# A change to a kernel

A Trainium2 kernel in Tile for eight cores. Each change is traced through the code before it is run; then its result is given, and at the end why.

## The inputs

From the reference program:

~~~python
kernel_name = 'mk_seq_postln_d1_jaxref_r8_d7400a'
~~~

The reference program's inputs, by name, type and shape, before any split over the cores:

~~~text
L0_attn_x: bfloat16 [4, 512, 128]
L0_attn_qkv_w: bfloat16 [384, 128]
L0_attn_qkv_b: bfloat16 [384]
L0_attn_fc_w: bfloat16 [128, 128]
L0_attn_fc_b: bfloat16 [128]
L0_ffn_w1_w: bfloat16 [512, 128]
L0_ffn_w1_s: bfloat16 [512]
L0_ffn_w2_w: bfloat16 [512, 128]
L0_ffn_w2_s: bfloat16 [512]
L0_ffn_h1_w: bfloat16 [512, 512]
L0_ffn_h1_s: bfloat16 [512]
L0_ffn_h2_w: bfloat16 [512, 512]
L0_ffn_h2_s: bfloat16 [512]
L0_ffn_w3_w: bfloat16 [128, 512]
L0_ffn_w3_s: bfloat16 [128]
~~~

## The kernel

This version passes the check below.

~~~python
import contextlib
import math
import concourse.bass as bass
import concourse.tile as tile
from concourse import mybir
from concourse.libnrt import ArmIdentity
from concourse.kernels.custom_comms.operand import get_peer_info
AF = mybir.ActivationFunctionType
OP = mybir.AluOpType
AX = mybir.AxisListType
ENG = mybir.EngineType
F32 = mybir.dt.float32
BF = mybir.dt.bfloat16
SCALE = 8 ** -0.5
EPS = 1e-5
SHIFT = 70.0 / SCALE
ARMS = 128
def input_shard_spec():
    return {"L0_attn_x": (("core_a", "core_b"), None, None)}
def _rank_addr(arm, r):
    want = arm.logical - arm.logical % 8 + r
    for k in range(ARMS):
        a = ArmIdentity(k, n=ARMS)
        if a.logical == want and a.pa.rid == arm.pa.rid:
            return a.pa
    raise ValueError(want)
def kernel(tc, ins, outs):
    nc = tc.nc
    out = outs[0]
    with tc.sbuf_pool(name="cst", bufs=1) as cst, tc.sbuf_pool(name="wrk", bufs=2) as wrk, \
            tc.sbuf_pool(name="pp", bufs=3) as pp, \
            tc.psum_pool(name="ps", bufs=2) as ps:
        order = {ENG.PE, ENG.Activation, ENG.DVE, ENG.Pool, ENG.SP}
        k = _Kernel(tc, nc, ins, cst, wrk, ps, pp)
        with tc.manual_schedule(engines=order):
            k.start()
        with contextlib.ExitStack() as spool:
            k.pss = spool.enter_context(tc.psum_pool(name="pss", bufs=2))
            with tc.manual_schedule(engines=order):
                k.front()
            with tc.manual_schedule(engines={ENG.Activation}):
                k.attend()
                spool.close()
                nc.gpsimd.memset(k.every[:], 0.0)
                with tc.collective(replica_groups=[list(range(8))], shared_outs=[k.every[:]], sems=1) as cc, \
                        tc.psum_pool(name="pst", bufs=4, reuse_waits="tile") as k.pst:
                    k.cc = cc
                    k.tail()
        o2 = out[:, :, :].rearrange("b (r p t) e -> p (b r) t e", r=2, p=128)
        nc.sync.dma_start(out=o2, in_=k.every[:])
class _Kernel:
    def __init__(self, tc, nc, ins, cst, wrk, ps, pp):
        self.tc, self.nc, self.ins, self.cst, self.wrk, self.ps, self.pp = tc, nc, ins, cst, wrk, ps, pp
    def c(self, shape, name, dt=BF):
        return self.cst.tile(shape, dt, name=name)
    def ld(self, eng, shape, name, src):
        t = self.c(shape, name)
        eng.dma_start(out=t[:], in_=src)
        return t
    def start(self):
        nc, ins, g, v = self.nc, self.ins, self.nc.gpsimd, self.nc.vector
        self.hb = nc.tensor.partition_id() % 2
        x = ins["L0_attn_x"]
        self.xk = self.ld(nc.sync, [128, 2, 2, 128], "xk", x[0, :, :].rearrange("(h p t) d -> p h t d", h=2, p=128))
        self.wn = self.ld(nc.scalar, [128, 3, 128], "wn", ins["L0_attn_qkv_w"][:, :].rearrange("(c p) d -> p c d", p=128))
        nc.scalar.preload_act_table_set("natural_log_exp_and_others")
        col = lambda n: ins[n].rearrange("(p o) -> p o", p=128)
        wv4 = lambda n: ins[n][:, :].rearrange("(p c) d -> p c d", c=4)
        self.brow0 = self.ld(nc.sync, [1, 384], "brow0", ins["L0_attn_qkv_b"].rearrange("(o e) -> o e", o=1))
        self.wsrc, self.ssrc = {}, {}
        for n, full in (("1", "w1"), ("2", "w2"), ("h1", "h1"), ("h2", "h2")):
            wide = 512 if n[0] == "h" else 128
            self.ssrc[n] = self.ld(nc.sync, [128, 4], "s" + n, col(f"L0_ffn_{full}_s"))
            self.wsrc[n] = self.ld(nc.sync, [128, 4, wide], "n" + n, wv4(f"L0_ffn_{full}_w"))
        self.ssrc["3"] = self.ld(nc.sync, [128, 1], "s3", col("L0_ffn_w3_s"))
        self.wsrc["3"] = self.ld(nc.sync, [128, 512], "n3", ins["L0_ffn_w3_w"][:, :])
        self.vb = self.c([128, 1], "vb")
        nc.sync.dma_start(out=self.vb[:], in_=ins["L0_attn_qkv_b"].rearrange("(h s j) -> h j s", s=3, j=8)[:, :, 2])
        self.fcw = self.ld(nc.sync, [128, 128], "fcw", ins["L0_attn_fc_w"][:, :])
        self.fcb = self.ld(nc.sync, [128, 1], "fcb", col("L0_attn_fc_b"))
        self.zz = self.c([128, 512], "zz")
        v.memset(self.zz[:], 0.0)
        self.wTp = self.c([128, 2, 8, 32], "wTp")
        v.memset(self.wTp[:], 0.0)
        self.bpad = self.c([1, 8, 32], "bpad")
        v.memset(self.bpad[:], 0.0)
        v.memset(self.bpad[:, :, 16:18], -SHIFT)
        self.one1 = self.c([1, 256], "one1")
        v.memset(self.one1[:], 1.0)
        self.every = self.c([128, 8, 2, 128], "every")
        self.mine = self.c([128, 2, 128], "mine")
        self.ident = ident = self.c([128, 128], "ident")
        g.memset(ident[:], 0.0)
        hm = self.c([128, 4, 2], "hm", F32)
        g.memset(hm[:], 1.0)
        spr = self.c([128, 4, 2], "spr", F32)
        g.memset(spr[:], 0.0)
        self.selN = self.c([128, 4, 32], "selN")
        g.memset(self.selN[:], 0.0)
        g.affine_select(out=ident[:], in_=ident[:], compare_op=OP.not_equal, fill=1.0, base=0,
                        pattern=[[-1, 128]], channel_multiplier=1)
        g.affine_select(out=hm[:], in_=hm[:], compare_op=OP.is_ge, fill=0.0, base=0,
                        pattern=[[-32, 4], [-8, 2]], channel_multiplier=1)
        g.affine_select(out=hm[:], in_=hm[:], compare_op=OP.is_ge, fill=0.0, base=7,
                        pattern=[[32, 4], [8, 2]], channel_multiplier=-1)
        g.affine_select(out=spr[:], in_=spr[:], compare_op=OP.not_equal, fill=1.0, base=-16,
                        pattern=[[-32, 4], [-1, 2]], channel_multiplier=1)
        g.tensor_copy(self.selN[:, :, 16:18], hm[:])
        self.tiny = self.c([128, 1], "tiny", F32)
        g.memset(self.tiny[:], 1e-30)
        self.eps = self.c([128, 1], "eps", F32)
        g.memset(self.eps[:], EPS)
        self.nhalf = self.c([128, 1], "nhalf", F32)
        g.memset(self.nhalf[:], -0.5)
        self.vaug = self.c([128, 4, 16, 9], "vaug")
        g.memset(self.vaug[:, :, :, 8:9], 1.0)
        self.onesd = self.c([128, 128], "onesd")
        g.memset(self.onesd[:], 1.0 / 128)
        hs = self.c([128, 4, 2], "hs", F32)
        v.tensor_tensor(hs[:], hm[:], spr[:], op=OP.add)
        self.mk = self.c([128, 2, 2], "mk", F32)
        v.tensor_reduce(out=self.mk[:].rearrange("p i j -> p (i j)"),
                        in_=hs[:].rearrange("p (r i) j -> p (i j) r", r=2), axis=AX.X, op=OP.add)
        self.kneg = self.c([128, 1], "kneg", F32)
        v.tensor_reduce(out=self.kneg[:], in_=spr[:].rearrange("p g j -> p (g j)"), axis=AX.X, op=OP.add, negate=True)
        self.rb = self.c([128, 1], "rb", F32)
        v.tensor_scalar(self.rb[:], self.kneg[:], 1.0, -200.0, op0=OP.add, op1=OP.mult)
    def dummy(self, k, n=256):
        for _ in range(k):
            self.nc.tensor.matmul(self.dm[:, 0:n], lhsT=self.zz[:, 0:128], rhs=self.zz[:, 0:n], start=True, stop=True)
    def front(self):
        nc, ps, wrk, v, a, pe = self.nc, self.ps, self.wrk, self.nc.vector, self.nc.scalar, self.nc.tensor
        ident, wTp, vaug = self.ident, self.wTp, self.vaug
        self.sp, self.pt, self.o, self.x1T, self.ab, self.on, self.y, self.oT = {}, {}, {}, {}, {}, {}, {}, {}
        self.dm = ps.tile([128, 512], F32, name="dm", tag="o")
        pe.matmul(self.dm[:, 0:256], lhsT=self.zz[:, 0:128], rhs=self.zz[:, bass.ds(self.hb * 256, 256)], start=True, stop=True)
        self.dummy(3)
        xp = ps.tile([128, 512], BF, name="xp", tag="m")
        for i in range(4):
            pe.transpose(xp[:, i * 128:(i + 1) * 128], self.xk[:, i // 2, i % 2, :], ident[:])
        self.xT = xT = self.c([128, 512], "xT")
        v.tensor_copy(xT[:], xp[:])
        wp = ps.tile([128, 384], BF, name="wp", tag="m")
        for i in range(3):
            pe.transpose(wp[:, i * 128:(i + 1) * 128], self.wn[:, i, :], ident[:])
        wpv = wp[:].rearrange("d (h a s j) -> d s h a j", a=2, s=3, j=8)
        v.tensor_copy(wTp[:, 1, :, 0:16].rearrange("d h (a j) -> d h a j", a=2), wpv[:, 1])
        a.copy(wTp[:, 0, :, 0:16].rearrange("d h (a j) -> d h a j", a=2), wpv[:, 0])
        v.tensor_copy(self.bpad[:, :, 0:16].rearrange("o h (a j) -> o h a j", a=2),
                      self.brow0[:].rearrange("o (h a s j) -> o s h a j", a=2, s=3, j=8)[:, 0])
        self.dummy(1)
        wTv = self.c([128, 128], "wTv")
        a.copy(wTv[:].rearrange("d (h j) -> d h j", j=8), wp[:].rearrange("d (h s j) -> d s h j", s=3, j=8)[:, 2])
        kT = self.kT = [self.c([128, 512], f"kT{i}") for i in range(2)]
        qm = self.qm = [[self.c([128, 2, 2, 128], f"qm{i}{t}") for t in range(2)] for i in range(2)]
        selN = self.selN[:].rearrange("p g r -> p (g r)")
        def projk(i, dst):
            pe.matmul(dst, lhsT=wTp[:, 1, 4 * i:4 * i + 4].rearrange("d g r -> d (g r)"), rhs=xT[:], start=True, stop=True)
        def projq(i, dst):
            pe.matmul(dst, lhsT=self.bpad[:, 4 * i:4 * i + 4].rearrange("o g r -> o (g r)"), rhs=self.one1[:], start=True, stop=False)
            pe.matmul(dst, lhsT=wTp[:, 0, 4 * i:4 * i + 4].rearrange("d g r -> d (g r)"),
                      rhs=xT[:, bass.ds(self.hb * 256, 256)], start=False, stop=True)
        def qfin(i, t, src, ct):
            xq = wrk.tile([128, 128], BF, name=f"xq{i}{t}", tag="xq")
            v.tensor_tensor(xq[:], src, ct, op=OP.add)
            for gi in range(2):
                for j in range(2):
                    v.tensor_scalar(qm[i][t][:, gi, j], xq[:], self.mk[:, gi, j:j + 1], None, op0=OP.mult)
        qsq = [self.c([128, 256], f"qsq{i}") for i in range(2)]
        ksq = [self.c([128, 512], f"ksq{i}") for i in range(2)]
        k2 = [self.c([128, 1], f"k2{i}", F32) for i in range(2)]
        kp0 = self.pss.tile([128, 2, 512], F32, name="kp0", tag="s")
        qp0 = ps.tile([128, 256], F32, name="qp0", tag="o")
        projk(0, kp0[:, 0])
        projq(0, qp0[:])
        a.activation(ksq[0][:], kp0[:, 0], AF.Square)
        a.activation(qsq[0][:], qp0[:], AF.Square)
        v.tensor_scalar(kT[0][:], kp0[:, 0], self.kneg[:], None, op0=OP.add)
        kn = ps.tile([128, 512], F32, name="kn0", tag="m")
        pe.matmul(kn[:], lhsT=selN, rhs=ksq[0][:], start=True, stop=True)
        qn0 = ps.tile([128, 256], F32, name="qn0", tag="m")
        pe.matmul(qn0[:], lhsT=selN, rhs=qsq[0][:], start=True, stop=True)
        v.tensor_reduce(out=k2[0][:], in_=kn[:], axis=AX.X, op=OP.max)
        lq = self.c([128, 128], "lq", F32)
        a.activation(lq[:], qn0[:, 0:128], AF.Ln, bias=self.tiny[:], scale=k2[0][:])
        ct = self.c([128, 128], "ct")
        a.activation(ct[:], lq[:], AF.Exp, bias=self.rb[:], scale=0.5)
        self.dummy(9)
        vp = self.pss.tile([128, 2, 512], F32, name="vp", tag="s")
        for kt in range(4):
            pe.matmul(vp[:, 0, kt * 128:(kt + 1) * 128], lhsT=xT[:, kt * 128:(kt + 1) * 128], rhs=wTv[:], start=True, stop=True)
        self.dummy(6)
        qfin(0, 0, qp0[:, 0:128], ct[:])
        self.consts2()
        self.S(0)
        self.dummy(1)
        self.S(1)
        v.tensor_copy(vaug[:, :, :, 0:8], vp[:, 0].rearrange("p (k h j) -> p k h j", k=4, j=8))
        qk = self.c([128, 128], "qk", F32)
        v.tensor_scalar(qk[:], qn0[:, 128:256], k2[0][:], 1e-30, op0=OP.mult, op1=OP.add)
        self.attend = lambda: self._attend(locals_)
        locals_ = dict(qk=qk, k2=k2, qsq=qsq, ksq=ksq, kT=kT, projk=projk, projq=projq, qfin=qfin, qp0=qp0, selN=selN)
    def _attend(self, d):
        nc, ps, wrk, v, a, pe = self.nc, self.ps, self.wrk, self.nc.vector, self.nc.scalar, self.nc.tensor
        qk, k2, qsq, ksq, kT, projk, projq, qfin, qp0, selN = (d[n] for n in "qk k2 qsq ksq kT projk projq qfin qp0 selN".split())
        cr = self.c([128, 128], "cr")
        qk1 = self.c([128, 256], "qk1", F32)
        cr1 = self.c([128, 256], "cr1")
        def guard_t1_ln():
            a.activation(qk[:], qk[:], AF.Ln)
        def guard_t1_act():
            a.activation(cr[:], qk[:], AF.Exp, bias=self.rb[:], scale=0.5)
        def k1():
            self.kp1 = ps.tile([128, 512], F32, name="kp1", tag="m")
            projk(1, self.kp1[:])
            v.tensor_scalar(kT[1][:], self.kp1[:], self.kneg[:], None, op0=OP.add)
            v.tensor_tensor(ksq[1][:], kT[1][:], kT[1][:], op=OP.mult)
        def qf01():
            qfin(0, 1, qp0[:, 128:256], cr[:])
        def q1():
            self.qp1 = ps.tile([128, 256], F32, name="qp1", tag="m")
            projq(1, self.qp1[:])
            v.tensor_copy(self.qs1[:], self.qp1[:])
        self.qs1 = self.c([128, 256], "qs1", F32)
        def q1_act():
            a.activation(qsq[1][:], self.qs1[:], AF.Square)
        def kn1():
            kn_ = ps.tile([128, 512], F32, name="kn1", tag="m")
            pe.matmul(kn_[:], lhsT=selN, rhs=ksq[1][:], start=True, stop=True)
            v.tensor_reduce(out=k2[1][:], in_=kn_[:], axis=AX.X, op=OP.max)
        def qn1():
            qn_ = ps.tile([128, 256], F32, name="qn1", tag="m")
            pe.matmul(qn_[:], lhsT=selN, rhs=qsq[1][:], start=True, stop=True)
            v.tensor_scalar(qk1[:], qn_[:], k2[1][:], 1e-30, op0=OP.mult, op1=OP.add)
        def guard_s1_ln():
            a.activation(qk1[:], qk1[:], AF.Ln)
        def guard_s1_act():
            a.activation(cr1[:], qk1[:], AF.Exp, bias=self.rb[:], scale=0.5)
        def qfin1():
            qfin(1, 0, self.qs1[:, 0:128], cr1[:, 0:128])
            qfin(1, 1, self.qs1[:, 128:256], cr1[:, 128:256])
        h = lambda n, c: (lambda: self.hprep(n, c))
        acts = {0: guard_t1_ln, 1: guard_t1_act, 2: q1_act, 4: guard_s1_ln, 5: guard_s1_act}
        fill = {
            0: [k1], 1: [qf01, q1, lambda: self.w12prep(0)], 2: [kn1, lambda: self.w12prep(1)], 3: [qn1, h("h1", 0)], 4: [h("h1", 1)],
            5: [qfin1, h("h1", 2)], 6: [h("h1", 3)], 7: [h("h2", 0)], 8: [h("h2", 1)], 9: [h("h2", 2)],
            10: [h("h2", 3)], 11: [self.fcprep, self.bprep, lambda: self.norm(0), lambda: self.ypre(0)],
            12: [lambda: self.fc(0), self.w3prep], 13: [lambda: self.ln1(0)], 14: [lambda: self.x1t(0)],
        }
        for n in range(16):
            self.EX(n)
            if n in acts:
                acts[n]()
            if n + 2 < 16:
                self.S(n + 2)
            self.AV(n)
            self.dummy_o(n, 2 if n < 5 else 1)
            for f in fill.get(n, []):
                f()
    def tail(self):
        a = self.nc.scalar
        a.preload_act_table_set("gelu_and_others")
        self.norm(1)
        self.ypre(1)
        self.l12(0)
        self.fc(1)
        g0 = self.glu(0)
        self.ln1(1)
        p0 = self.hl(0, "h1", g0)
        self.x1t(1)
        self.l12(1)
        r0 = self.gelu(0, "h1", p0)
        g1 = self.glu(1)
        p0 = self.hl(0, "h2", r0)
        r0 = self.gelu(0, "h2", p0)
        p1 = self.hl(1, "h1", g1)
        f0 = self.fin(0, r0)
        r1 = self.gelu(1, "h1", p1)
        self.ln2(0, f0)
        p1 = self.hl(1, "h2", r1)
        r1 = self.gelu(1, "h2", p1)
        f1 = self.fin(1, r1)
        self.ln2(1, f1)
        self.send()
    def consts2(self):
        g, s = self.nc.gpsimd, self
        s.cen = s.c([128, 128], "cen")
        g.tensor_scalar(s.cen[:], s.ident[:], 1.0 / 128, None, op0=OP.subtract)
        s.cen2 = s.c([128, 128], "cen2")
        g.tensor_scalar(s.cen2[:], s.cen[:], 2.0, None, op0=OP.mult)
        s.wt, s.ws = {}, {}
        for n, cs, extra in (("1", 4, 1.0), ("2", 4, 0.5), ("h1", 4, 1.0), ("h2", 4, 1.0), ("3", 1, 1.0)):
            f = s.c([128, cs], f"sf{n}", F32)
            g.tensor_copy(f[:], s.ssrc[n][:])
            src = s.wsrc[n]
            w = s.ws[n] = s.c(list(src.shape), f"ws{n}")
            for k in range(cs):
                sl = (slice(None), k) if cs > 1 else (slice(None),)
                g.tensor_scalar(w[sl], src[sl], f[:, k:k + 1], extra, op0=OP.mult, op1=OP.mult)
    chunks = [(t, st, gp, kp) for st in range(2) for t in range(2) for gp in range(2) for kp in range(2)]
    def S(self, n):
        t, st, gi, kp = self.chunks[n]
        sp = self.sp[n] = self.pss.tile([128, 2, 2, 2, 128], F32, name=f"s{n}", tag="s")
        for kk in range(2):
            for b in range(2):
                r = 64 * b
                k0 = (2 * kp + kk) * 128
                self.nc.tensor.matmul(sp[:, b, kk], lhsT=self.kT[st][r:r + 64, k0:k0 + 128],
                                      rhs=self.qm[st][t][r:r + 64, gi], start=True, stop=True)
    def EX(self, n):
        self.pt[n] = self.pp.tile([128, 2, 2, 2, 128], BF, name=f"p{n}", tag="p")
        self.nc.scalar.activation(self.pt[n][:], self.sp[n][:], AF.Exp, scale=SCALE)
    def AV(self, n):
        t, st, gi, kp = self.chunks[n]
        if t not in self.o:
            self.o[t] = self.ps.tile([128, 512], F32, name=f"o{t}", tag="o")
        ov = self.o[t][:, 0:144].rearrange("p (h j) -> p h j", j=9)
        for kk in range(2):
            for b in range(2):
                for j in range(2):
                    h = 8 * st + 2 * (2 * b + gi) + j
                    kt = 2 * kp + kk
                    self.nc.tensor.matmul(ov[:, h], lhsT=self.pt[n][:, b, kk, j], rhs=self.vaug[:, kt, h],
                                          start=(kt == 0 and h == 0), stop=(kt == 3), skip_group_check=True)
    def dummy_o(self, n, k=1):
        t = self.chunks[n][0]
        for _ in range(k):
            self.nc.tensor.matmul(self.o[t][:, 144:512], lhsT=self.zz[:, 0:128], rhs=self.zz[:, 0:368],
                                  start=False, stop=False, skip_group_check=True)
    def fcprep(self):
        nc, ps = self.nc, self.ps
        fp = ps.tile([128, 128], F32, name="fp", tag="m")
        nc.tensor.matmul(fp[:], lhsT=self.fcw[:], rhs=self.cen[:], start=True, stop=True)
        fcT = self.wt["fc"] = self.c([128, 128], "fcT")
        nc.vector.tensor_copy(fcT[:], fp[:])
    def bprep(self):
        nc, ps = self.nc, self.ps
        bp = ps.tile([1, 128], F32, name="bp", tag="m")
        nc.tensor.matmul(bp[:], lhsT=self.vb[:], rhs=self.wt["fc"][:], start=True, stop=False)
        nc.tensor.matmul(bp[:], lhsT=self.fcb[:], rhs=self.cen[:], start=False, stop=True)
        self.brow = self.c([1, 128], "brow")
        nc.vector.tensor_copy(self.brow[:], bp[:])
    def w12prep(self, i):
        nc = self.nc
        if i == 0:
            self.p12 = self.ps.tile([128, 2, 4, 128], BF, name="p12", tag="m")
        for c in range(4):
            nc.tensor.transpose(self.p12[:, i, c], self.ws["12"[i]][:, c, :], self.ident[:])
        if i == 1:
            w = self.wt["12"] = self.c([128, 2, 4, 128], "T12")
            nc.vector.tensor_copy(w[:], self.p12[:])
    def hprep(self, name, c):
        nc = self.nc
        if c == 0:
            self.wt[name] = self.c([128, 4, 4, 128], f"T{name}")
        if c % 2 == 0:
            self.ph = self.ps.tile([128, 4, 2, 128], BF, name=f"p{name}{c}", tag="m")
        sv = self.ws[name][:, c, :].rearrange("o (i k) -> o k i", k=4)
        for k in range(4):
            nc.tensor.transpose(self.ph[:, k, c % 2], sv[:, k], self.ident[:])
        if c % 2 == 1:
            nc.vector.tensor_copy(self.wt[name][:, :, c - 1:c + 1, :], self.ph[:])
    def w3prep(self):
        nc = self.nc
        p = self.ps.tile([128, 4, 128], F32, name="p3", tag="m")
        sv = self.ws["3"][:].rearrange("o (i k) -> o k i", k=4)
        for k in range(4):
            nc.tensor.matmul(p[:, k], lhsT=sv[:, k], rhs=self.cen[:], start=True, stop=True)
        w = self.wt["3"] = self.c([128, 4, 128], "T3")
        nc.vector.tensor_copy(w[:], p[:])
    def norm(self, t):
        nc, wrk, ps = self.nc, self.wrk, self.ps
        ov = self.o[t][:, 0:144].rearrange("p (h j) -> p h j", j=9)
        rc = wrk.tile([128, 16, 1], F32, name=f"rc{t}", tag="rc")
        nc.vector.reciprocal(rc[:], ov[:, :, 8:9])
        on = wrk.tile([128, 16, 8], BF, name=f"on{t}", tag="on")
        nc.vector.tensor_tensor(on[:], ov[:, :, 0:8], rc[:].to_broadcast([128, 16, 8]), op=OP.mult)
        self.on[t] = on
    def ypre(self, t):
        nc, ps = self.nc, self.ps
        y = self.y[t] = ps.tile([128, 129], F32, name=f"y{t}", tag="m")
        nc.vector.memset(y[:, 128:129], (128 * EPS) ** 0.5)
        nc.tensor.matmul(y[:, 0:128], lhsT=self.xT[:, bass.ds(self.hb * 256 + t * 128, 128)], rhs=self.cen2[:], start=True, stop=False)
        nc.tensor.matmul(y[:, 0:128], lhsT=self.one1[:, 0:128], rhs=self.brow[:], start=False, stop=False)
    def fc(self, t):
        nc, wrk, ps = self.nc, self.wrk, self.ps
        tp = ps.tile([128, 128], BF, name=f"tp{t}", tag="m")
        nc.tensor.transpose(tp[:], self.on[t][:].rearrange("p h j -> p (h j)"), self.ident[:])
        oT = wrk.tile([128, 128], BF, name=f"oT{t}", tag="oT")
        nc.vector.tensor_copy(oT[:], tp[:])
        nc.tensor.matmul(self.y[t][:, 0:128], lhsT=oT[:], rhs=self.wt["fc"][:], start=False, stop=True)
    def rstd(self, t, y, nm):
        nc, wrk = self.nc, self.wrk
        j2 = wrk.tile([128, 129], BF, name=f"j{nm}{t}", tag="j2")
        ss = wrk.tile([128, 1], F32, name=f"ss{nm}{t}", tag="ss")
        nc.scalar.activation(j2[:], y[:], AF.Square, scale=128 ** -0.5, accum_out=ss[:])
        rs = wrk.tile([128, 1], F32, name=f"rs{nm}{t}", tag="rs")
        nc.gpsimd.tensor_tensor(rs[:], ss[:], self.nhalf[:], op=OP.pow)
        return rs
    def ln1(self, t):
        nc, wrk = self.nc, self.wrk
        if t == 0:
            st = wrk.tile([128, 6], F32, name="st", tag="st")
            nc.vector.bn_stats(st[:], self.y[t][:, 0:128])
            mv = wrk.tile([128, 2], F32, name="mv", tag="mv")
            nc.vector.bn_aggr(mv[:], st[:])
            nc.vector.tensor_scalar(mv[:, 1:2], mv[:, 1:2], EPS, None, op0=OP.add)
            rs = wrk.tile([128, 1], F32, name="rs0", tag="rs")
            nc.gpsimd.tensor_tensor(rs[:], mv[:, 1:2], self.nhalf[:], op=OP.pow)
        else:
            rs = self.rstd(t, self.y[t], "a")
        self.x1 = wrk.tile([128, 128], BF, name=f"x1{t}", tag="x1")
        nc.vector.tensor_scalar(self.x1[:], self.y[t][:, 0:128], rs[:], None, op0=OP.mult)
    def x1t(self, t):
        nc, wrk, ps = self.nc, self.wrk, self.ps
        tp = ps.tile([128, 128], BF, name=f"xtp{t}", tag="m")
        nc.tensor.transpose(tp[:], self.x1[:], self.ident[:])
        self.x1T[t] = wrk.tile([128, 128], BF, name=f"x1T{t}", tag="x1T")
        nc.vector.tensor_copy(self.x1T[t][:], tp[:])
    def l12(self, t):
        self.ab[t] = []
        for hf in range(2):
            ab = self.pst.tile([128, 2, 2, 128], F32, name=f"ab{t}{hf}", tag="t")
            for i in range(2):
                for c in range(2):
                    self.nc.tensor.matmul(ab[:, i, c], lhsT=self.wt["12"][:, i, 2 * hf + c], rhs=self.x1T[t][:],
                                          start=True, stop=True)
            self.ab[t].append(ab)
    def glu(self, t):
        nc, wrk = self.nc, self.wrk
        gts = []
        for hf in range(2):
            ab = self.ab[t][hf]
            th = wrk.tile([128, 2, 128], F32, name=f"th{t}{hf}", tag=f"th{hf}")
            u = wrk.tile([128, 2, 128], F32, name=f"u{t}{hf}", tag=f"u{hf}")
            gt = wrk.tile([128, 2, 128], BF, name=f"g{t}{hf}", tag=f"g{hf}")
            nc.scalar.activation(th[:], ab[:, 0], AF.Tanh, scale=0.5)
            nc.vector.scalar_tensor_tensor(out=u[:], in0=th[:], scalar=1.0, in1=ab[:, 0], op0=OP.add, op1=OP.mult)
            nc.vector.tensor_tensor(gt[:], u[:], ab[:, 1], op=OP.mult)
            gts.append(gt)
        return gts
    def hl(self, t, name, src):
        ps = [self.pst.tile([128, 2, 128], F32, name=f"h{name}{t}{hf}", tag="t") for hf in range(2)]
        for ks, hf in (((0, 1), 0), ((0, 1), 1), ((2, 3), 0), ((2, 3), 1)):
            for k in ks:
                for c in range(2):
                    self.nc.tensor.matmul(ps[hf][:, c], lhsT=self.wt[name][:, k, 2 * hf + c],
                                          rhs=src[k // 2][:, k % 2], start=(k == 0 and c == 0),
                                          stop=(k == 3), skip_group_check=True)
        return ps
    def gelu(self, t, name, p):
        rs = []
        for hf in range(2):
            r = self.wrk.tile([128, 2, 128], BF, name=f"r{name}{t}{hf}", tag=f"r{name}{hf}")
            self.nc.scalar.activation(r[:], p[hf][:], AF.Gelu)
            rs.append(r)
        return rs
    def fin(self, t, src):
        nc = self.nc
        f = self.ps.tile([128, 129], F32, name=f"f{t}", tag="o")
        nc.vector.memset(f[:, 128:129], (128 * EPS) ** 0.5)
        nc.tensor.matmul(f[:, 0:128], lhsT=self.x1T[t][:], rhs=self.cen[:], start=True, stop=False)
        for k in range(4):
            nc.tensor.matmul(f[:, 0:128], lhsT=src[k // 2][:, k % 2], rhs=self.wt["3"][:, k], start=False, stop=(k == 3))
        return f
    def ln2(self, t, f):
        nc, wrk = self.nc, self.wrk
        rs = self.rstd(t, f, "b")
        nc.vector.tensor_scalar(self.mine[:, t], f[:, 0:128], rs[:], None, op0=OP.mult)
    def send(self):
        tc, cc, every, mine = self.tc, self.cc, self.every, self.mine
        for arm in tc.SwitchCoreId([ENG.Pool, ENG.DVE], n=ARMS):
            r = arm.logical % 8
            if r != 0:
                pi = get_peer_info(arm.pa, _rank_addr(arm, 0))
                cc.remote_dma(every[:, r], mine[:], remote_sem=cc.sems[0], pid=pi.peer_pid,
                              routing_id=pi.peer_routing_id, dma_engine_mask=pi.peer_dma_mask)
            else:
                tot = sum(bin(get_peer_info(_rank_addr(arm, k), arm.pa).peer_dma_mask).count("1") for k in range(1, 8))
                cc.wait_entry_barrier(synchronizes=[every[:]])
                self.nc.vector.tensor_copy(every[:, 0], mine[:])
                cc.wait_inc(cc.sems[0], tot, acquire=[every[:]])
~~~

## The check

Each version is built for the chip and then run in the instruction-level simulator with its race detector on. The run must end, and the outputs must be finite and agree with the reference within bounds. A version can fail by a data race, a semaphore race, a deadlock, NaN or inf, wrong values, a read of memory that it has not written, or a refusal by the build. The simulator fills memory that was never written with NaN and refuses most reads of bytes that still belong to an earlier tile. Tile gives a tile its slot at its first write; tiles of one tag take their slots in the order in which the code first writes them, while other ready work may be reordered; a deadlock over slots is found when the kernel is built.

## Change 1, to the kernel above

~~~diff
--- before.py
+++ after.py
@@ -41,7 +41,6 @@
             with tc.manual_schedule(engines={ENG.Activation}):
                 k.attend()
                 spool.close()
-                nc.gpsimd.memset(k.every[:], 0.0)
                 with tc.collective(replica_groups=[list(range(8))], shared_outs=[k.every[:]], sems=1) as cc, \
                         tc.psum_pool(name="pst", bufs=4, reuse_waits="tile") as k.pst:
                     k.cc = cc
~~~

### Trace

1. One hunk, in `kernel`. It removes `nc.gpsimd.memset(k.every[:], 0.0)`, which stood after `spool.close()` and before `tc.collective(..., shared_outs=[k.every[:]], sems=1)`. It touches the SBUF tile `every`, shape [128, 8, 2, 128] bf16, and one instruction on the Pool queue. No PSUM bank, pool tag, shape or semaphore expression changes.

2. Size and place. Per partition `every` has 8·2·128 = 2048 elements, or 4096 bytes. It comes from `self.c([128, 8, 2, 128], "every")` in pool `cst` with `bufs=1`, under its own name. The tile remains declared and used, so the space need does not grow.

3. All remaining uses of `every`:
 - `shared_outs=[k.every[:]]` declares it as the collective's target.
 - `cc.remote_dma(every[:, r], mine[:], ...)` runs where `r != 0`.
 - `cc.wait_entry_barrier(synchronizes=[every[:]])`, `tensor_copy(every[:, 0], mine[:])` and `cc.wait_inc(..., acquire=[every[:]])` run where `r == 0`.
 - `nc.sync.dma_start(out=o2, in_=k.every[:])` stands outside the switch, so every core runs it.

 Nothing in `start`, `front`, `_attend`, `consts2` or `tail` writes the tile.

4. Does core 0 still have all its bytes? Slot 0 comes from the local copy, 2·128 = 256 elements per partition. Core 1 sends to `every[:, 1]`, core 4 to `every[:, 4]` and core 7 to `every[:, 7]`. With cores 2, 3, 5 and 6 that makes 256 + 7·256 = 2048 elements, the whole tile. `tot` sums the mask bits over k = 1..7, and the wait on `cc.sems[0]` acquires all of `every`. The Trainium skill's page on DMA says that only the full completion count means all data has landed, and this wait asks for the full sum over the seven senders. Core 0 therefore never relied on the zeros, and its output stays complete.

5. Could removing the memset open a race on core 0? The memset was an earlier write that incoming data had to follow. With it gone there is one fewer write to order. The local copy covers slot 0 only, and no sender targets slot 0. The copy and the remote writes are disjoint, and the final DMA follows the acquire. No new pair of conflicting accesses appears on this core.

6. Which bytes does core 1 read? Its arm evaluates `r = 1` and calls `_rank_addr(arm, 0)`, so the data goes to core 0's copy of `every`. The slice `every[:, r]` names bytes of the destination core here, not local ones. No arm sends to a rank other than 0, so core 1 receives nothing. It also skips the `tensor_copy`, which sits in the `else`. It then reaches the unconditional `dma_start` from `k.every[:]` and reads 4096 bytes per partition. Their only local writer was the removed memset.

7. Core 4 does the same with `r = 4`: it sends slot 4 away and keeps none of the eight slots locally. Core 7 likewise. On seven of eight cores the source of the output DMA has 0 of 2048 elements written per partition.

8. Might `shared_outs` supply the bytes? It names a region for the collective and gives no value. Any ordering or allocation it brings moves no data into core 1's tile. Might an earlier tenant's finite data sit there? `cst` has `bufs=1`, is opened first and stays open throughout, and `every` has its own name, so no earlier tile of this kernel filled that slot. The simulator's fill of unwritten memory is NaN.

9. Might the check ignore those cores? In the earlier version their output was zeros, so their values may well not be compared with the reference. That does not remove the read itself: the DMA is executed on each core, and its source is unwritten. The suspicion stands.

10. Pool neighbours of the removed instruction: before it come `consts2` and the `pow` of `ln1(0)`; after it come the `pow` operations of `rstd` and the switch arm. None reads `every`, and no explicit wait counted the memset. No deadlock follows from the removal.

11. Weighing. Core 0 is sound. On cores 1 to 7 the final `dma_start` reads a tile that nothing there has written, on every schedule. The first fault expected is that read of never-written memory. NaN in the output is the second face of the same fault, and would be the form reported if the DMA itself is let through. A race or deadlock is not indicated.

Verdict before the run: it reads memory that it has not written, or goes out of bounds (chance of passing: 7 in 100).

### Result

The version read memory that it had not written, or went out of bounds.

~~~text
concourse.bass_interp.WorkerFailure: Worker process crashed during simulation: 7 (exit code 1)
Worker 7 raised RuntimeError: Attempt to read data for sbuf tensor every_152 (id: 26) accessed memory that's uninitialized
~~~

## Why change 1 failed

Another version passed the same check. Against the failing version (the hunks that bear on the fault; 5 others are left out):

~~~diff
--- before.py
+++ after.py
@@ -41,6 +43,7 @@
             with tc.manual_schedule(engines={ENG.Activation}):
                 k.attend()
                 spool.close()
+                k.clear()
                 with tc.collective(replica_groups=[list(range(8))], shared_outs=[k.every[:]], sems=1) as cc, \
                         tc.psum_pool(name="pst", bufs=4, reuse_waits="tile") as k.pst:
                     k.cc = cc
@@ -280,7 +284,85 @@
         r1 = self.gelu(1, "h2", p1)
         f1 = self.fin(1, r1)
         self.ln2(1, f1)
+        self.redo()
         self.send()
+    def clear(self):
+        e = self.every[:].rearrange("p r t d -> p (r t d)")
+        self.nc.gpsimd.tensor_scalar(e[:, 0:512], self.ws["3"][:], 0.0, None, op0=OP.mult)
+        for w in range(1, 4):
+            self.nc.gpsimd.tensor_copy(e[:, 512 * w:512 * w + 512], e[:, 0:512])
+    def flag(self):
+        nc, wrk, ps = self.nc, self.wrk, self.ps
+        lm = wrk.tile([128, 2], F32, name="lm", tag="lm")
+        for t in range(2):
+            ov = self.o[t][:, 0:144].rearrange("p (h j) -> p h j", j=9)
+            nc.vector.tensor_reduce(out=lm[:, t:t + 1], in_=ov[:, :, 8], axis=AX.X, op=OP.min)
+        ok = wrk.tile([128, 2], BF, name="ok", tag="ok")
+        nc.vector.tensor_scalar(ok[:], lm[:], L_MIN, None, op0=OP.is_ge)
+        cp = ps.tile([1, 2], F32, name="cp", tag="m")
+        nc.tensor.matmul(cp[:], lhsT=self.onesc[:], rhs=ok[:], start=True, stop=True)
+        self.cnt = wrk.tile([1, 2], mybir.dt.int32, name="cnt", tag="cnt")
+        nc.vector.tensor_copy(self.cnt[:], cp[:])
+    def redo(self):
+        tc, nc, wrk = self.tc, self.nc, self.wrk
+        engines = [ENG.PE, ENG.Activation, ENG.DVE]
+        n0, n1 = (nc.values_load(self.cnt[0:1, t:t + 1], engines=engines, min_val=0, max_val=128) for t in range(2))
+        with tc.If(n0 + n1 < 256):
+            for t in range(2):
+                self.exact(t)
+                self.norm(t)
+                self.ypre(t)
+                self.fc(t)
+                self.lnx(t, self.y[t], "a")
+                self.x1 = wrk.tile([128, 128], BF, name=f"xx1{t}", tag="x1")
+                nc.vector.tensor_scalar(self.x1[:], self.y[t][:, 0:128], self.rx[:], None, op0=OP.mult)
+                self.x1t(t)
+                self.l12(t)
+                r = self.gelu(t, "h1", self.hl(t, "h1", self.glu(t)))
+                r = self.gelu(t, "h2", self.hl(t, "h2", r))
+                f = self.fin(t, r)
+                self.lnx(t, f, "b")
+                nc.vector.tensor_scalar(self.mine[:, t], f[:, 0:128], self.rx[:], None, op0=OP.mult)
+    def lnx(self, t, y, nm):
+        nc, wrk = self.nc, self.wrk
+        j2 = wrk.tile([128, 129], BF, name=f"xj{nm}{t}", tag="j2")
+        self.rx = wrk.tile([128, 1], F32, name=f"rx{nm}{t}", tag="rs")
+        nc.scalar.activation(j2[:], y[:], AF.Square, scale=128 ** -0.5, accum_out=self.rx[:])
+        nc.scalar.activation(self.rx[:], self.rx[:], AF.Ln)
+        nc.scalar.activation(self.rx[:], self.rx[:], AF.Exp, scale=-0.5)
+    def exact(self, t):
+        nc, wrk, pe, v = self.nc, self.wrk, self.nc.tensor, self.nc.vector
+        o = self.o[t] = self.ps.tile([128, 512], F32, name=f"xo{t}", tag="o")
+        ov = o[:, 0:144].rearrange("p (h j) -> p h j", j=9)
+        for st in range(2):
+            qp = self.ps.tile([128, 128], F32, name=f"xqp{t}{st}", tag="m")
+            pe.matmul(qp[:], lhsT=self.bpad[:, 4 * st:4 * st + 4].rearrange("o g r -> o (g r)"),
+                      rhs=self.one1[:, 0:128], start=True, stop=False)
+            pe.matmul(qp[:], lhsT=self.wTp[:, 0, 4 * st:4 * st + 4].rearrange("d g r -> d (g r)"),
+                      rhs=self.xT[:, bass.ds(self.hb * 256 + t * 128, 128)], start=False, stop=True)
+            qs = wrk.tile([128, 128], BF, name=f"xqs{t}{st}", tag="xqs")
+            v.tensor_scalar(qs[:], qp[:], SCALE, None, op0=OP.mult)
+            qh = wrk.tile([128, 8, 128], BF, name=f"xqh{t}{st}", tag="xqh")
+            v.tensor_tensor(qh[:], qs[:].unsqueeze(1).to_broadcast([128, 8, 128]),
+                            self.hm[:].rearrange("p g j -> p (g j)").unsqueeze(2).to_broadcast([128, 8, 128]), op=OP.mult)
+            for i in range(0, 8, 2):
+                nm = wrk.tile([128, 2], F32, name=f"xm{t}{st}{i}", tag="xm")
+                p = wrk.tile([128, 2, 512], BF, name=f"xp{t}{st}{i}", tag="xp")
+                tp = self.pst.tile([128, 2, 4, 128], BF, name=f"xt{t}{st}{i}", tag="t")
+                pT = wrk.tile([128, 2, 4, 128], BF, name=f"xpT{t}{st}{i}", tag="xpT")
+                for j in range(2):
+                    s = self.pst.tile([128, 512], F32, name=f"xs{t}{st}{i}{j}", tag="t")
+                    pe.matmul(s[:], lhsT=qh[:, i + j], rhs=self.kT[st][:], start=True, stop=True)
+                    v.tensor_reduce(out=nm[:, j:j + 1], in_=s[:], axis=AX.X, op=OP.max, negate=True)
+                    nc.scalar.activation(p[:, j], s[:], AF.Exp, bias=nm[:, j:j + 1])
+                    for k in range(4):
+                        pe.transpose(tp[:, j, k], p[:, j, 128 * k:128 * k + 128], self.ident[:])
+                v.tensor_copy(pT[:], tp[:])
+                for j in range(2):
+                    h = 8 * st + i + j
+                    for k in range(4):
+                        pe.matmul(ov[:, h], lhsT=pT[:, j, k], rhs=self.vaug[:, k, h], start=(k == 0 and h == 0),
+                                  stop=(k == 3), skip_group_check=True)
     def consts2(self):
         g, s = self.nc.gpsimd, self
         s.cen = s.c([128, 128], "cen")
~~~

The cause is the removed `nc.gpsimd.memset(k.every[:], 0.0)`. The code decides it: a core with `r != 0` only sends, with `cc.remote_dma(every[:, r], mine[:], ...)`, and `_rank_addr(arm, 0)` makes rank 0 the destination. The `tensor_copy(every[:, 0], mine[:])` stands in the `else` arm. So on ranks 1 to 7 nothing writes the local `every`, yet every core runs `nc.sync.dma_start(out=o2, in_=k.every[:])`. The message names worker 7 and `every_152`. It does not name the instruction; likely it is this DMA, the only printed local read of `every`. Waiting adds no bytes: `cc.wait_inc` only holds later accesses, and a total padded at the join writes nothing.

In the repair, `k.clear()` stands in the old place. It writes elements 0 to 511 as `ws["3"]` times 0.0 and copies them to three more blocks: 4 · 512 = 2048 elements, the whole tile. The zeros are filler, since the passing versions store zeros on seven cores. Rank 0 fills all eight slots from one copy and seven sends. The repair therefore satisfies the checker without changing rank 0's result.

On a chip (not run) ranks 1 to 7 would store leftover SBUF bytes in place of zeros, while rank 0's output stays whole. By the code only the checker objects, unless someone reads the other ranks' outputs.

The trace in hindsight. The forecast was right, and for the real cause. Steps 6 and 7 decided it: the slice names rank 0's memory, the local copy is in the `else` arm, and the output DMA is unconditional. Recounted: 8·2·128 = 2048 elements, 4096 bytes, and 256 + 7·256 = 2048 on rank 0. Step 9's remark that the other cores' values "may well not be compared" was a guess about the comparison, fairly marked as such. The result settles the doubts of steps 8 and 9: `shared_outs` supplied no bytes, and the read was refused although those outputs had been zeros before. It also settles step 11's alternative: the run stopped at the read, before any report of NaN.

To carry over. When a clear of a gather buffer is removed, check for each rank separately who writes its local copy before an unconditional read. Sends to rank 0 fill only rank 0's buffer, and a declared wait writes nothing.
